# A change to a kernel

A Trainium2 kernel in Tile for eight cores. Each change is traced through the code before it is run; then its result is given, and at the end why.

## The inputs

From the reference program:

~~~python
kernel_name = 'mk_xattn_seq_d2_seqx_r8_7b0e6e'
~~~

The reference program's inputs, by name, type and shape, before any split over the cores:

~~~text
x: bfloat16 [16, 128, 256]
ctx_2048: bfloat16 [16, 128, 256]
L0_xattn_Wq: bfloat16 [16, 128]
L0_xattn_bq: bfloat16 [16]
L0_xattn_Wk: bfloat16 [16, 128]
L0_xattn_bk: bfloat16 [16]
L0_xattn_Wv: bfloat16 [128, 128]
L0_xattn_bv: bfloat16 [128]
L1_xattn_ln1_scale: bfloat16 [256]
L1_xattn_ln1_offset: bfloat16 [256]
L1_xattn_wq1: bfloat16 [256, 2048]
L1_xattn_bq1: bfloat16 [2048]
L1_xattn_wk1: bfloat16 [256, 2048]
L1_xattn_bk1: bfloat16 [2048]
L1_xattn_wv1: bfloat16 [256, 2048]
L1_xattn_bv1: bfloat16 [2048]
L1_xattn_wo1: bfloat16 [2048, 256]
L1_xattn_bo1: bfloat16 [256]
L1_xattn_bias_k1: bfloat16 [1, 1, 16, 128]
L1_xattn_bias_v1: bfloat16 [1, 1, 16, 128]
L1_xattn_ln2_scale: bfloat16 [256]
L1_xattn_ln2_offset: bfloat16 [256]
L1_xattn_wq2: bfloat16 [256, 2048]
L1_xattn_bq2: bfloat16 [2048]
L1_xattn_wk2: bfloat16 [256, 2048]
L1_xattn_bk2: bfloat16 [2048]
L1_xattn_wv2: bfloat16 [256, 2048]
L1_xattn_bv2: bfloat16 [2048]
L1_xattn_wo2: bfloat16 [2048, 256]
L1_xattn_bo2: bfloat16 [256]
L1_xattn_bias_k2: bfloat16 [1, 1, 16, 128]
L1_xattn_bias_v2: bfloat16 [1, 1, 16, 128]
L1_xattn_ln_mlp_scale: bfloat16 [256]
L1_xattn_ln_mlp_offset: bfloat16 [256]
L1_xattn_w_fc1: bfloat16 [256, 1024]
L1_xattn_b_fc1: bfloat16 [1024]
L1_xattn_w_fc2: bfloat16 [1024, 256]
L1_xattn_b_fc2: bfloat16 [256]
~~~

## The kernel

This version passes the check below.

~~~python
import concourse.bass as bass
from concourse import mybir
AF = mybir.ActivationFunctionType
AX = mybir.AxisListType
OP = mybir.AluOpType
F32 = mybir.dt.float32
BF = mybir.dt.bfloat16
ET = mybir.EngineType
ALL = ("core_a", "core_b", "hbm")
H = 16
CSCALE = 128.0 ** -0.5
def input_shard_spec():
    return {"x": (ALL, None, None), "ctx_2048": (ALL, None, None)}
def kernel(tc, ins, outs):
    nc = tc.nc
    out = outs[0]
    I = {k.replace("L1_xattn_", ""): v for k, v in ins.items()}
    with tc.sbuf_pool(name="wts", bufs=1) as W, tc.sbuf_pool(name="work", bufs=2) as S, \
            tc.psum_pool(name="psum", bufs=1) as P, \
            tc.manual_schedule(engines={ET.PE, ET.DVE, ET.Activation, ET.Pool}):
        BUFS = {"q": 1, "f": 2, "s": 2, "t": 1, "av": 1, "o": 1}
        def pf(name, tag):
            return P.tile([128, 512], F32, name=name, tag=tag, bufs=BUFS[tag])
        def pb(name, tag):
            return P.tile([128, 1024], BF, name=name, tag=tag, bufs=BUFS[tag])
        x1 = W.tile([128, 2, 256], BF, name="x1")
        cx = W.tile([128, 2, 256], BF, name="cx")
        wqk = W.tile([16, 2, 128], BF, name="wqk")
        wv0 = W.tile([128, 128], BF, name="wv0")
        bq0 = W.tile([16, 1], BF, name="bq0")
        nc.sync.dma_start(out=x1[:], in_=ins["x"][:, :, :].rearrange("b p d -> p b d"))
        nc.sync.dma_start(out=wqk[:, 0, :], in_=ins["L0_xattn_Wq"][:, :])
        nc.sync.dma_start(out=wqk[:, 1, :], in_=ins["L0_xattn_Wk"][:, :])
        nc.sync.dma_start(out=bq0[:], in_=ins["L0_xattn_bq"][:].unsqueeze(1))
        nc.sync.dma_start(out=cx[:], in_=ins["ctx_2048"][:, :, :].rearrange("b p d -> p b d"))
        wk, wv, wq, wo = {}, {}, {}, {}
        def cols(name, n=4):
            src = I[name][:, :].rearrange("(c p) f -> p c f", p=128)
            w = 2048 // n
            t = [W.tile([128, 2, w], BF, name=f"{name}_{j}") for j in range(n)]
            def ld(j):
                nc.sync.dma_start(out=t[j][:], in_=src[:, :, j * w:(j + 1) * w])
            def col(c, lo, hi):
                return t[lo // w][:, c, lo % w:(hi - 1) % w + 1]
            return col, ld
        def rows(name):
            t = [W.tile([128, 8, 256], BF, name=f"{name}_{j}") for j in range(2)]
            def ld(j):
                nc.sync.dma_start(out=t[j][:], in_=I[name][j * 1024:(j + 1) * 1024, :].rearrange("(h p) f -> p h f", p=128))
            return (lambda h: t[h // 8][:, h % 8, :]), ld
        wk[1], ldk = cols("wk1")
        wq[1], ldq = cols("wq1")
        wv[1], ldv = cols("wv1")
        wo[1], ldo = rows("wo1")
        ldk(0)
        nc.sync.dma_start(out=wv0[:], in_=ins["L0_xattn_Wv"][:, :])
        for j in range(1, 4):
            ldk(j)
        ldq(0)
        ldv(0)
        ldq(1)
        ldv(1)
        ldo(0)
        ldq(2)
        ldv(2)
        ldq(3)
        ldv(3)
        ldo(1)
        idb = W.tile([128, 128], BF, name="idb")
        zrow = W.tile([128, 512], BF, name="zrow")
        nc.vector.memset(zrow[:], 0.0)
        nc.vector.memset(idb[:], 0.0)
        nc.gpsimd.affine_select(out=idb[:], in_=idb[:], compare_op=OP.not_equal, fill=1.0, base=0,
                                pattern=[[-1, 128]], channel_multiplier=1)
        tab = W.tile([128, 1], F32, name="tab")
        nc.scalar.activation(tab[:], zrow[:, 0:1], AF.Exp)
        vec = {}
        VR = {1: 87, 2: 90}
        def load_vec(a, eng):
            vec[a] = W.tile([VR[a], 128], BF, name=f"vec{a}")
            def row(dst, n, src):
                eng.dma_start(out=vec[a][dst:dst + n, :], in_=src)
            def heads(nm):
                return I[f"{nm}{a}"][:].rearrange("(h k) -> h k", k=128)
            if a == 1:
                row(86, 1, ins["L0_xattn_bv"][:].unsqueeze(0))
            row(82, 2, I[f"ln{a}_scale"][:].rearrange("(h k) -> h k", k=128))
            row(84, 2, I[f"ln{a}_offset"][:].rearrange("(h k) -> h k", k=128))
            row(0, 16, heads("bq"))
            row(16, 16, heads("bk"))
            row(32, 16, I[f"bias_k{a}"][0, 0, :, :])
            row(48, 16, heads("bv"))
            row(64, 16, I[f"bias_v{a}"][0, 0, :, :])
            row(80, 2, heads("bo"))
            if a == 2:
                row(86, 2, I["ln_mlp_scale"][:].rearrange("(h k) -> h k", k=128))
                row(88, 2, I["ln_mlp_offset"][:].rearrange("(h k) -> h k", k=128))
        load_vec(1, nc.gpsimd)
        wk[2], ldk2 = cols("wk2", 2)
        wv[2], ldv2 = cols("wv2", 2)
        wq[2], ldq2 = cols("wq2", 2)
        wo[2], ldo2 = rows("wo2")
        wf1 = W.tile([128, 2, 1024], BF, name="wf1")
        wf2 = W.tile([128, 8, 256], BF, name="wf2")
        ldk2(0)
        load_vec(2, nc.sync)
        ldk2(1)
        for f in (ldv2, ldq2, ldo2):
            f(0)
            f(1)
        nc.sync.dma_start(out=wf1[:], in_=I["w_fc1"][:, :].rearrange("(c p) f -> p c f", p=128))
        nc.sync.dma_start(out=wf2[:], in_=I["w_fc2"][:, :].rearrange("(c p) f -> p c f", p=128))
        bf1 = W.tile([128, 1024], BF, name="bf1")
        bf2 = W.tile([128, 256], BF, name="bf2")
        ones = W.tile([128, 128], BF, name="ones")
        mhalf = W.tile([128, 1], F32, name="mhalf")
        nc.gpsimd.memset(mhalf[:], -0.5)
        wlp = []
        for b in range(2):
            t = W.tile([128, 128], BF, name=f"wlp{b}")
            nc.gpsimd.memset(t[:], 0.0)
            nc.gpsimd.memset(t[:, 16:17], 1.0)
            wlp.append(t)
        bvoT = {}
        for a in (1, 2):
            bvoT[a] = W.tile([128, 2, 128], BF, name=f"bvoT{a}")
            nc.gpsimd.memset(bvoT[a][:], 0.0)
        cxT = W.tile([128, 2, 2, 128], BF, name="cxT")
        kT, v, vT, prm, bvo = {}, {}, {}, {}, {}
        for a in (1, 2):
            kT[a] = W.tile([128, 16, 2, 129], BF, name=f"kT{a}")
            v[a] = W.tile([128, 2, 2048], BF, name=f"v{a}")
        def cp(eng, out_, in_):
            if eng == "v":
                nc.vector.tensor_copy(out_, in_)
            else:
                nc.scalar.copy(out_, in_)
        def prep_vec(a):
            tvp = pb(f"vecp{a}", "t")
            nc.tensor.transpose(tvp[:, 0:VR[a]], vec[a][:], idb[0:VR[a], 0:VR[a]])
            t = W.tile([128, VR[a]], F32, name=f"vT{a}")
            nc.vector.tensor_copy(t[:], tvp[:, 0:VR[a]])
            vT[a] = t
            lnp = W.tile([128, 4], F32, name=f"lnp{a}")
            nc.gpsimd.tensor_scalar(lnp[:], t[:, 82:86], CSCALE, None, op0=OP.mult)
            bqs = W.tile([128, 16], F32, name=f"bqs{a}")
            nc.gpsimd.tensor_scalar(bqs[:], t[:, 0:16], CSCALE, None, op0=OP.mult)
            for b in range(2):
                nc.gpsimd.tensor_tensor(kT[a][:, :, b, 128], t[:, 32:48], t[:, 16:32], op=OP.subtract)
            bvm = W.tile([128, 16, 2], BF, name=f"bvm{a}")
            nc.gpsimd.tensor_tensor(bvm[:, :, 0], t[:, 64:80], t[:, 48:64], op=OP.subtract)
            nc.gpsimd.tensor_copy(bvm[:, :, 1], t[:, 48:64])
            prm[a] = (lnp, bqs, bvm)
        def k_unit(a, g, eng="s"):
            ps = pf(f"kp{a}_{g}", "f")
            for j in range(2):
                h = g * 2 + j
                for c in range(2):
                    nc.tensor.matmul(ps[:, j * 256:(j + 1) * 256], lhsT=wk[a](c, h * 128, (h + 1) * 128),
                                     rhs=cxT[:, c, :, :].rearrange("p b t -> p (b t)"), start=(c == 0), stop=(c == 1))
            cp(eng, kT[a][:, g * 2:g * 2 + 2, :, 0:128], ps[:].rearrange("p (h b t) -> p h b t", h=2, b=2))
        def v_unit(a, b, j, eng="s"):
            ps = pf(f"vp{a}_{j}_{b}", "f")
            for c in range(2):
                nc.tensor.matmul(ps[:], lhsT=cxT[:, c, b, :], rhs=wv[a](c, j * 512, (j + 1) * 512), start=(c == 0), stop=(c == 1))
            cp(eng, v[a][:, b, j * 512:(j + 1) * 512], ps[:])
        def bvo_unit(a, eng=None):
            ps = pf(f"bvop{a}", "f")
            bvm = prm[a][2]
            for c in range(2):
                for h in range(H):
                    nc.tensor.matmul(ps[:, (c * 16 + h) * 2:(c * 16 + h) * 2 + 2], lhsT=wo[a](h)[:, c * 128:(c + 1) * 128],
                                     rhs=bvm[:, h, :], start=True, stop=True)
            t = bvoT[a]
            cst = W.tile([128, 2], F32, name=f"cst{a}")
            pv = ps[:, 0:64].rearrange("p (c h u) -> p c h u", c=2, h=16)
            nc.vector.tensor_reduce(cst[:], pv[:, :, :, 1], axis=AX.X, op=OP.add)
            nc.vector.tensor_copy(t[:, :, 0:16], pv[:, :, :, 0])
            nc.vector.tensor_tensor(t[:, :, 16], cst[:], vT[a][:, 80:82], op=OP.add)
            bvo[a] = (t, W.tile([128, 256], BF, name=f"bvo{a}"))
        def bvo_fin(a, eng=None):
            t, r = bvo[a]
            tpp = pb(f"bvotp{a}", "f")
            for c in range(2):
                nc.tensor.transpose(tpp[:, c * 128:(c + 1) * 128], t[:, c, :], idb[:])
            nc.vector.tensor_copy(r[:], tpp[:, 0:256])
        def ln_a(xin, nm):
            st = S.tile([128, 6], F32, name=f"bs_{nm}", tag="bs")
            nc.vector.bn_stats(st[:], xin[:])
            mv = S.tile([128, 2], F32, name=f"mv_{nm}", tag="mv")
            nc.vector.bn_aggr(mv[:], st[:])
            ve = S.tile([128, 1], F32, name=f"ve_{nm}", tag="ve")
            nc.vector.tensor_scalar(ve[:], mv[:, 1:2], 1e-5, None, op0=OP.add)
            rstd = S.tile([128, 1], F32, name=f"rstd_{nm}", tag="rstd")
            nc.gpsimd.tensor_tensor(rstd[:], ve[:], mhalf[:], op=OP.pow)
            return xin, mv, rstd, nm
        def ln_b(p):
            xin, mv, rstd, nm = p
            xh = S.tile([128, 256], BF, name=f"xh_{nm}", tag="xh")
            nc.vector.tensor_scalar(xh[:], xin[:], mv[:, 0:1], rstd[:], op0=OP.subtract, op1=OP.mult)
            return xh
        def ln_T(xh, sc, off, nm):
            tpp = pb(f"hTp_{nm}", "t")
            for c in range(2):
                nc.tensor.transpose(tpp[:, c * 128:(c + 1) * 128], xh[:, c * 128:(c + 1) * 128], idb[:])
            hT = S.tile([128, 2, 128], BF, name=f"hT_{nm}", tag="hT")
            nc.vector.tensor_scalar(hT[:, 0, :], tpp[:, 0:128], sc[:, 0:1], off[:, 0:1], op0=OP.mult, op1=OP.add)
            nc.scalar.activation(hT[:, 1, :], tpp[:, 128:256], AF.Identity, bias=off[:, 1:2], scale=sc[:, 1:2])
            return hT
        class St:
            pass
        def a_begin(a, b, hT, xin):
            s = St()
            s.a, s.b, s.hT, s.xin, s.nm_ = a, b, hT, xin, f"{a}{b}"
            s.qT = S.tile([128, 16, 128], BF, name=f"qT_{s.nm_}", tag="qT")
            s.nm = S.tile([128, 16], F32, name=f"nm_{s.nm_}", tag="nm")
            s.sm = S.tile([128, 16], F32, name=f"sm_{s.nm_}", tag="sm")
            s.rs = S.tile([128, 16], F32, name=f"rs_{s.nm_}", tag="rs")
            s.we = S.tile([128, 16, 129], BF, name=f"we_{s.nm_}", tag="we")
            s.w = S.tile([128, 16, 129], BF, name=f"w_{s.nm_}", tag="w")
            s.wT = S.tile([128, 17, 128], BF, name=f"wT_{s.nm_}", tag="wT")
            s.cT = S.tile([128, 16, 128], BF, name=f"cT_{s.nm_}", tag="cT")
            return s
        def stQ(s, g):
            ps = pf(f"qp_{s.nm_}_{g}", "q")
            for j in range(4):
                h = g * 4 + j
                for c in range(2):
                    nc.tensor.matmul(ps[:, j * 128:(j + 1) * 128], lhsT=wq[s.a](c, h * 128, (h + 1) * 128),
                                     rhs=s.hT[:, c, :], start=(c == 0), stop=(c == 1))
            nc.vector.tensor_tensor(s.qT[:, g * 4:(g + 1) * 4, :], ps[:].rearrange("p (h q) -> p h q", h=4),
                                    prm[s.a][1][:, g * 4:(g + 1) * 4].unsqueeze(2).to_broadcast([128, 4, 128]), op=OP.add)
        def stS(s, g):
            for u in range(2):
                h0 = g * 4 + u * 2
                sp = pf(f"sp_{s.nm_}_{h0}", "s")
                for j in range(2):
                    nc.tensor.matmul(sp[:, j * 129:(j + 1) * 129], lhsT=s.qT[:, h0 + j, :], rhs=kT[s.a][:, h0 + j, s.b, :],
                                     start=True, stop=True)
                nc.vector.tensor_reduce(s.nm[:, h0:h0 + 2], sp[:, 0:258].rearrange("p (h t) -> p h t", h=2), axis=AX.X,
                                        op=OP.max, negate=True)
                for j in range(2):
                    h = h0 + j
                    nc.scalar.activation(s.we[:, h, :], sp[:, j * 129:(j + 1) * 129], AF.Exp, bias=s.nm[:, h:h + 1], scale=1.0,
                                         accum_out=s.sm[:, h:h + 1])
        def stN(s, g, u):
            h0 = g * 4 + u * 2
            nc.vector.reciprocal(s.rs[:, h0:h0 + 2], s.sm[:, h0:h0 + 2])
            nc.gpsimd.tensor_tensor(s.w[:, h0:h0 + 2, :], s.we[:, h0:h0 + 2, :],
                                    s.rs[:, h0:h0 + 2].unsqueeze(2).to_broadcast([128, 2, 129]), op=OP.mult)
            if g == 3 and u == 1:
                nc.gpsimd.tensor_copy(wlp[s.b][:, 0:16], s.w[:, :, 128])
        def stT(s, g):
            tpp = pb(f"wTp_{s.nm_}_{g}", "t")
            n = 5 if g == 3 else 4
            for j in range(n):
                src = s.w[:, g * 4 + j, 0:128] if j < 4 else wlp[s.b][:]
                nc.tensor.transpose(tpp[:, j * 128:(j + 1) * 128], src, idb[:])
            nc.vector.tensor_copy(s.wT[:, g * 4:g * 4 + n, :].rearrange("p h q -> p (h q)"), tpp[:, 0:n * 128])
        def stA(s, g, eng="s"):
            ap = pf(f"ap_{s.nm_}_{g}", "av")
            for j in range(4):
                h = g * 4 + j
                nc.tensor.matmul(ap[:, j * 128:(j + 1) * 128], lhsT=v[s.a][:, s.b, h * 128:(h + 1) * 128], rhs=s.wT[:, h, :],
                                 start=True, stop=True)
            cp(eng, s.cT[:, g * 4:(g + 1) * 4, :].rearrange("p h q -> p (h q)"), ap[:])
        def stO(s, g):
            if g == 0:
                s.op = pf(f"op_{s.nm_}", "o")
            for j in range(4):
                h = g * 4 + j
                nc.tensor.matmul(s.op[:, 0:256], lhsT=s.cT[:, h, :], rhs=wo[s.a](h), start=(h == 0), stop=False)
            if g == 3:
                nc.tensor.matmul(s.op[:, 0:256], lhsT=s.wT[:, 16, :], rhs=bvo[s.a][1][:], start=False, stop=True)
        def stE(s):
            s.xo = W.tile([128, 256], F32, name=f"x_{s.nm_}")
            nc.vector.tensor_tensor(s.xo[:], s.op[:, 0:256], s.xin[:], op=OP.add)
            return s.xo
        mine = [W.tile([128, 256], BF, name=f"mine{b}") for b in range(2)]
        class M:
            pass
        def mlp1(b, m, hT):
            m.g = S.tile([128, 8, 128], BF, name=f"g_{b}", tag="g")
            for u in range(2):
                ps = pf(f"f1p_{b}_{u}", "f")
                for j in range(4):
                    f = u * 4 + j
                    nc.tensor.matmul(ps[:, j * 128:(j + 1) * 128], lhsT=bf1[:, f * 128:(f + 1) * 128], rhs=ones[:],
                                     start=True, stop=False)
                    for c in range(2):
                        nc.tensor.matmul(ps[:, j * 128:(j + 1) * 128], lhsT=wf1[:, c, f * 128:(f + 1) * 128], rhs=hT[:, c, :],
                                         start=False, stop=(c == 1))
                nc.scalar.activation(m.g[:, u * 4:(u + 1) * 4, :].rearrange("p h q -> p (h q)"), ps[:], AF.Gelu)
        def mlp2(b, m, xin):
            op = pf(f"f2p_{b}", "q")
            nc.tensor.matmul(op[:, 0:256], lhsT=ones[:], rhs=bf2[:], start=True, stop=False)
            for f in range(8):
                nc.tensor.matmul(op[:, 0:256], lhsT=m.g[:, f, :], rhs=wf2[:, f, :], start=False, stop=(f == 7))
            nc.vector.tensor_tensor(mine[b][:], op[:, 0:256], xin[:], op=OP.add)
        every = [W.tile([128, 8, 256], BF, name=f"every{b}") for b in range(2)]
        ov = out[:, :, :].rearrange("(r b) p d -> b p r d", b=2)
        def send(b):
            with tc.collective(replica_groups=[list(range(8))], shared_outs=[every[b][:]], sems=1) as cc:
                (recv,) = cc.sems
                cc.remote_dma_broadcast_einops(every[b][:], mine[b][:], remote_sem=recv, repeat="R p f -> S p R f")
                cc.wait_inc(recv, 16, acquire=[every[b][:]])
            nc.sync.dma_start(out=ov[b], in_=every[b][:])
        wp = pf("warm", "f")
        def warm(n, w=512):
            for _ in range(n):
                nc.tensor.matmul(wp[:, 0:w], lhsT=zrow[:, 0:128], rhs=zrow[:, 0:w], start=True, stop=True)
        warm(5)
        gp = pf("gp", "av")
        nc.tensor.matmul(gp[:, 0:128], lhsT=wqk[:, 0, :], rhs=wqk[:, 1, :], start=True, stop=True)
        nc.tensor.matmul(gp[:, 128:129], lhsT=wqk[:, 1, :], rhs=bq0[:], start=True, stop=True)
        G = W.tile([128, 128], BF, name="G")
        g0 = W.tile([128, 1], F32, name="g0")
        nc.vector.tensor_copy(G[:], gp[:, 0:128])
        nc.vector.tensor_copy(g0[:], gp[:, 128:129])
        yp = pf("yp", "q")
        y = W.tile([128, 2, 256], BF, name="y")
        for b in range(2):
            nc.tensor.matmul(yp[:, b * 256:(b + 1) * 256], lhsT=G[:], rhs=x1[:, b, :], start=True, stop=True)
        nc.vector.tensor_scalar(y[:, 0, :], yp[:, 0:256], g0[:], None, op0=OP.add)
        nc.scalar.activation(y[:, 1, :], yp[:, 256:512], AF.Identity, bias=g0[:], scale=1.0)
        tp = pb("cxTp", "t")
        for c in range(2):
            for b in range(2):
                nc.tensor.transpose(tp[:, (c * 2 + b) * 128:(c * 2 + b + 1) * 128], cx[:, b, c * 128:(c + 1) * 128], idb[:])
        nc.scalar.copy(cxT[:].rearrange("p c b t -> p (c b t)"), tp[:, 0:512])
        L = [St(), St()]
        def l0S(b):
            s = L[b]
            s.sp = pf(f"s0_{b}", "s")
            for n in range(2):
                nc.tensor.matmul(s.sp[:, n * 256:(n + 1) * 256], lhsT=y[:, b, n * 128:(n + 1) * 128], rhs=cx[:, b, :],
                                 start=True, stop=True)
            s.nm = S.tile([128, 2], F32, name=f"nm0_{b}", tag="nm0")
            nc.vector.tensor_reduce(s.nm[:], s.sp[:].rearrange("p (n m) -> p n m", n=2), axis=AX.X, op=OP.max, negate=True)
            s.sm = S.tile([128, 2], F32, name=f"sm0_{b}", tag="sm0")
            s.e = S.tile([128, 2, 256], BF, name=f"e0_{b}", tag="e0")
            for n in range(2):
                nc.scalar.activation(s.e[:, n, :], s.sp[:, n * 256:(n + 1) * 256], AF.Exp, bias=s.nm[:, n:n + 1], scale=1.0,
                                     accum_out=s.sm[:, n:n + 1])
        def l0N(b):
            s = L[b]
            rs = S.tile([128, 2], F32, name=f"rs0_{b}", tag="rs0")
            nc.vector.reciprocal(rs[:], s.sm[:])
            s.en = S.tile([128, 2, 256], BF, name=f"en0_{b}", tag="en0")
            for n in range(2):
                nc.vector.tensor_scalar(s.en[:, n, :], s.e[:, n, :], rs[:, n:n + 1], None, op0=OP.mult)
        def l0T(b):
            tpp = pb(f"a0T_{b}", "t")
            for m in range(2):
                for n in range(2):
                    nc.tensor.transpose(tpp[:, m * 256 + n * 128:m * 256 + (n + 1) * 128], L[b].en[:, n, m * 128:(m + 1) * 128], idb[:])
            L[b].aT = S.tile([128, 2, 256], BF, name=f"aT0_{b}", tag="aT0")
            nc.vector.tensor_copy(L[b].aT[:].rearrange("p m n -> p (m n)"), tpp[:, 0:512])
        def l0O(b):
            op = pf(f"o0_{b}", "o" if b == 0 else "av")
            for m in range(2):
                nc.tensor.matmul(op[:, 0:256], lhsT=v0[:, b, m, :], rhs=L[b].aT[:, m, :], start=(m == 0), stop=(m == 1))
            L[b].x = W.tile([128, 256], F32, name=f"xa_{b}")
            nc.vector.scalar_tensor_tensor(L[b].x[:], op[:, 0:256], vT[1][:, 86:87], x1[:, b, :], op0=OP.add, op1=OP.add)
            L[b].ln = ln_a(L[b].x, f"1{b}")
        l0S(0)
        l0S(1)
        k_unit(1, 0)
        tv = pb("wvTp", "q")
        nc.tensor.transpose(tv[:, 0:128], wv0[:], idb[:])
        wv0T = W.tile([128, 128], BF, name="wv0T")
        nc.vector.tensor_copy(wv0T[:], tv[:, 0:128])
        k_unit(1, 1)
        l0N(0)
        vp = pf("v0p", "av")
        for b in range(2):
            for m in range(2):
                nc.tensor.matmul(vp[:, (b * 2 + m) * 128:(b * 2 + m + 1) * 128], lhsT=cx[:, b, m * 128:(m + 1) * 128],
                                 rhs=wv0T[:], start=True, stop=True)
        v0 = W.tile([128, 2, 2, 128], BF, name="v0")
        nc.scalar.copy(v0[:].rearrange("p b m c -> p (b m c)"), vp[:])
        k_unit(1, 2)
        prep_vec(1)
        l0T(0)
        k_unit(1, 3)
        l0N(1)
        l0O(0)
        k_unit(1, 4)
        l0T(1)
        k_unit(1, 5)
        L[0].xh = ln_b(L[0].ln)
        l0O(1)
        k_unit(1, 6)
        att = {}
        p1 = prm[1][0]
        att[(1, 0)] = a_begin(1, 0, ln_T(L[0].xh, p1[:, 0:2], p1[:, 2:4], "10"), L[0].x)
        k_unit(1, 7)
        L[1].xh = ln_b(L[1].ln)
        nc.gpsimd.memset(bf1[:], 0.0)
        nc.gpsimd.memset(bf2[:], 0.0)
        nc.gpsimd.memset(ones[:], 0.0)
        nc.gpsimd.memset(ones[0:1, :], 1.0)
        nc.sync.dma_start(out=bf1[0:1, :], in_=I["b_fc1"][:].unsqueeze(0))
        nc.sync.dma_start(out=bf2[0:1, :], in_=I["b_fc2"][:].unsqueeze(0))
        def K(a, g):
            return lambda e: k_unit(a, g, e)
        def V(a, b, j):
            return lambda e: v_unit(a, b, j, e)
        fill = {0: [V(1, 0, 0), V(1, 0, 1)],
                1: [V(1, 0, 2), V(1, 0, 3)],
                2: [V(1, 1, 0), V(1, 1, 1)],
                3: [lambda e: bvo_unit(1), V(1, 1, 2)],
                4: [V(1, 1, 3), K(2, 0), lambda e: bvo_fin(1)],
                5: [K(2, 1), K(2, 2)],
                6: [K(2, 3), K(2, 4)],
                7: [K(2, 5)],
                8: [K(2, 6), K(2, 7)],
                9: [lambda e: bvo_unit(2), V(2, 0, 0)],
                10: [V(2, 0, 1), lambda e: bvo_fin(2)],
                11: [V(2, 0, 2), V(2, 0, 3)],
                12: [V(2, 1, 0)],
                13: [V(2, 1, 1)],
                14: [V(2, 1, 2)],
                15: [V(2, 1, 3)]}
        order = [(1, 0), (1, 1), (2, 0), (2, 1)]
        def step(i):
            return att[order[i // 4]], i % 4
        lnp_, lnx, mm = {}, {}, {}
        for i in range(18):
            fl = list(fill.get(i, []))
            if i >= 2:
                stT(*step(i - 2))
            if 1 <= i <= 16:
                stN(*step(i - 1), 0)
            if i < 16:
                stQ(*step(i))
            if 1 <= i <= 16:
                stN(*step(i - 1), 1)
            if i in (6, 10, 14):
                s = att[order[(i - 6) // 4]]
                lnp_[(s.a, s.b)] = ln_a(stE(s), f"{s.a + 1}{s.b}")
            if i == 4:
                prep_vec(2)
            if i == 16:
                gl = W.tile([128, 1], F32, name="gl")
                nc.scalar.activation(gl[:], att[(2, 1)].sm[:, 15:16], AF.Gelu)
                mm[0] = M()
                mlp1(0, mm[0], hT0)
            if fl:
                fl.pop(0)("v")
            if i >= 2:
                stA(*step(i - 2), "s" if i < 16 else "v")
            for f in fl:
                f("s")
            if i < 16:
                stS(*step(i))
            if i >= 2:
                stO(*step(i - 2))
            if i in (6, 10, 14):
                s = att[order[(i - 6) // 4]]
                lnx[(s.a, s.b)] = ln_b(lnp_[(s.a, s.b)])
            if i == 2:
                att[(1, 1)] = a_begin(1, 1, ln_T(L[1].xh, p1[:, 0:2], p1[:, 2:4], "11"), L[1].x)
            if i in (7, 11):
                b = (i - 7) // 4
                p2 = prm[2][0]
                att[(2, b)] = a_begin(2, b, ln_T(lnx[(1, b)], p2[:, 0:2], p2[:, 2:4], f"2{b}"), att[(1, b)].xo)
            if i == 15:
                hT0 = ln_T(lnx[(2, 0)], vT[2][:, 86:88], vT[2][:, 88:90], "30")
        s = att[(2, 1)]
        lx = ln_a(stE(s), "31")
        mlp2(0, mm[0], att[(2, 0)].xo)
        xh = ln_b(lx)
        send(0)
        hT1 = ln_T(xh, vT[2][:, 86:88], vT[2][:, 88:90], "31")
        mm[1] = M()
        mlp1(1, mm[1], hT1)
        mlp2(1, mm[1], s.xo)
        send(1)
~~~

## The check

Each version is built for the chip and then run in the instruction-level simulator with its race detector on. The run must end, and the outputs must be finite and agree with the reference within bounds. A version can fail by a data race, a semaphore race, a deadlock, NaN or inf, wrong values, a read of memory that it has not written, or a refusal by the build. The simulator fills memory that was never written with NaN and refuses most reads of bytes that still belong to an earlier tile. Tile gives a tile its slot at its first write; tiles of one tag take their slots in the order in which the code first writes them, while other ready work may be reordered; a deadlock over slots is found when the kernel is built. The race detector takes semaphore waits and drains, with what follows from them, as order. Queue order serves between TensorE's matmuls and transposes, except in the row-tile case below; on another engine it does not order a compute instruction's write after an earlier compute instruction's read, whatever the distance. It also counts as data races, when nothing orders them, two engines on one PSUM bank and 32-partition quadrant, reads included; two matmuls from different row tiles of one tiling mode into one bank and quadrant; and two Pool instructions in which different Q7 cores both read or both write the same 16 partitions, the cores being counted from each operand's start partition. A wait on an engine's compute instruction covers its earlier compute instructions. Most reads of SBUF or PSUM bytes last written under another tensor's name are refused, padding included.

## Change 1, to the kernel above

~~~diff
--- before.py
+++ after.py
@@ -113,8 +113,6 @@
         bf1 = W.tile([128, 1024], BF, name="bf1")
         bf2 = W.tile([128, 256], BF, name="bf2")
         ones = W.tile([128, 128], BF, name="ones")
-        mhalf = W.tile([128, 1], F32, name="mhalf")
-        nc.gpsimd.memset(mhalf[:], -0.5)
         wlp = []
         for b in range(2):
             t = W.tile([128, 128], BF, name=f"wlp{b}")
@@ -158,12 +156,12 @@
                 for c in range(2):
                     nc.tensor.matmul(ps[:, j * 256:(j + 1) * 256], lhsT=wk[a](c, h * 128, (h + 1) * 128),
                                      rhs=cxT[:, c, :, :].rearrange("p b t -> p (b t)"), start=(c == 0), stop=(c == 1))
-            cp(eng, kT[a][:, g * 2:g * 2 + 2, :, 0:128], ps[:].rearrange("p (h b t) -> p h b t", h=2, b=2))
+            return lambda: cp(eng, kT[a][:, g * 2:g * 2 + 2, :, 0:128], ps[:].rearrange("p (h b t) -> p h b t", h=2, b=2))
         def v_unit(a, b, j, eng="s"):
             ps = pf(f"vp{a}_{j}_{b}", "f")
             for c in range(2):
                 nc.tensor.matmul(ps[:], lhsT=cxT[:, c, b, :], rhs=wv[a](c, j * 512, (j + 1) * 512), start=(c == 0), stop=(c == 1))
-            cp(eng, v[a][:, b, j * 512:(j + 1) * 512], ps[:])
+            return lambda: cp(eng, v[a][:, b, j * 512:(j + 1) * 512], ps[:])
         def bvo_unit(a, eng=None):
             ps = pf(f"bvop{a}", "f")
             bvm = prm[a][2]
@@ -189,23 +187,24 @@
             nc.vector.bn_stats(st[:], xin[:])
             mv = S.tile([128, 2], F32, name=f"mv_{nm}", tag="mv")
             nc.vector.bn_aggr(mv[:], st[:])
-            ve = S.tile([128, 1], F32, name=f"ve_{nm}", tag="ve")
-            nc.vector.tensor_scalar(ve[:], mv[:, 1:2], 1e-5, None, op0=OP.add)
             rstd = S.tile([128, 1], F32, name=f"rstd_{nm}", tag="rstd")
-            nc.gpsimd.tensor_tensor(rstd[:], ve[:], mhalf[:], op=OP.pow)
+            nc.gpsimd.tensor_scalar(rstd[:], mv[:, 1:2], 1e-5, -0.5, op0=OP.add, op1=OP.pow)
             return xin, mv, rstd, nm
         def ln_b(p):
             xin, mv, rstd, nm = p
             xh = S.tile([128, 256], BF, name=f"xh_{nm}", tag="xh")
             nc.vector.tensor_scalar(xh[:], xin[:], mv[:, 0:1], rstd[:], op0=OP.subtract, op1=OP.mult)
             return xh
-        def ln_T(xh, sc, off, nm):
-            tpp = pb(f"hTp_{nm}", "t")
+        def ln_T(xh, sc, off, nm, act=False):
+            tpp = pb(f"hTp_{nm}", "f")
             for c in range(2):
                 nc.tensor.transpose(tpp[:, c * 128:(c + 1) * 128], xh[:, c * 128:(c + 1) * 128], idb[:])
             hT = S.tile([128, 2, 128], BF, name=f"hT_{nm}", tag="hT")
             nc.vector.tensor_scalar(hT[:, 0, :], tpp[:, 0:128], sc[:, 0:1], off[:, 0:1], op0=OP.mult, op1=OP.add)
-            nc.scalar.activation(hT[:, 1, :], tpp[:, 128:256], AF.Identity, bias=off[:, 1:2], scale=sc[:, 1:2])
+            if act:
+                nc.scalar.activation(hT[:, 1, :], tpp[:, 128:256], AF.Identity, bias=off[:, 1:2], scale=sc[:, 1:2])
+            else:
+                nc.vector.tensor_scalar(hT[:, 1, :], tpp[:, 128:256], sc[:, 1:2], off[:, 1:2], op0=OP.mult, op1=OP.add)
             return hT
         class St:
             pass
@@ -228,6 +227,9 @@
                 for c in range(2):
                     nc.tensor.matmul(ps[:, j * 128:(j + 1) * 128], lhsT=wq[s.a](c, h * 128, (h + 1) * 128),
                                      rhs=s.hT[:, c, :], start=(c == 0), stop=(c == 1))
+            s.qp = ps
+        def stQe(s, g):
+            ps = s.qp
             nc.vector.tensor_tensor(s.qT[:, g * 4:(g + 1) * 4, :], ps[:].rearrange("p (h q) -> p h q", h=4),
                                     prm[s.a][1][:, g * 4:(g + 1) * 4].unsqueeze(2).to_broadcast([128, 4, 128]), op=OP.add)
         def stS(s, g):
@@ -257,12 +259,15 @@
                 src = s.w[:, g * 4 + j, 0:128] if j < 4 else wlp[s.b][:]
                 nc.tensor.transpose(tpp[:, j * 128:(j + 1) * 128], src, idb[:])
             nc.vector.tensor_copy(s.wT[:, g * 4:g * 4 + n, :].rearrange("p h q -> p (h q)"), tpp[:, 0:n * 128])
-        def stA(s, g, eng="s"):
+        def stA(s, g):
             ap = pf(f"ap_{s.nm_}_{g}", "av")
             for j in range(4):
                 h = g * 4 + j
                 nc.tensor.matmul(ap[:, j * 128:(j + 1) * 128], lhsT=v[s.a][:, s.b, h * 128:(h + 1) * 128], rhs=s.wT[:, h, :],
                                  start=True, stop=True)
+            s.ap = ap
+        def stAe(s, g, eng="s"):
+            ap = s.ap
             cp(eng, s.cT[:, g * 4:(g + 1) * 4, :].rearrange("p h q -> p (h q)"), ap[:])
         def stO(s, g):
             if g == 0:
@@ -279,10 +284,12 @@
         mine = [W.tile([128, 256], BF, name=f"mine{b}") for b in range(2)]
         class M:
             pass
-        def mlp1(b, m, hT):
+        def mlp1a(b, m, hT):
             m.g = S.tile([128, 8, 128], BF, name=f"g_{b}", tag="g")
+            m.ps = []
             for u in range(2):
                 ps = pf(f"f1p_{b}_{u}", "f")
+                m.ps.append(ps)
                 for j in range(4):
                     f = u * 4 + j
                     nc.tensor.matmul(ps[:, j * 128:(j + 1) * 128], lhsT=bf1[:, f * 128:(f + 1) * 128], rhs=ones[:],
@@ -290,7 +297,9 @@
                     for c in range(2):
                         nc.tensor.matmul(ps[:, j * 128:(j + 1) * 128], lhsT=wf1[:, c, f * 128:(f + 1) * 128], rhs=hT[:, c, :],
                                          start=False, stop=(c == 1))
-                nc.scalar.activation(m.g[:, u * 4:(u + 1) * 4, :].rearrange("p h q -> p (h q)"), ps[:], AF.Gelu)
+        def mlp1b(m):
+            for u in range(2):
+                nc.scalar.activation(m.g[:, u * 4:(u + 1) * 4, :].rearrange("p h q -> p (h q)"), m.ps[u][:], AF.Gelu)
         def mlp2(b, m, xin):
             op = pf(f"f2p_{b}", "q")
             nc.tensor.matmul(op[:, 0:256], lhsT=ones[:], rhs=bf2[:], start=True, stop=False)
@@ -365,12 +374,12 @@
             L[b].ln = ln_a(L[b].x, f"1{b}")
         l0S(0)
         l0S(1)
-        k_unit(1, 0)
+        k_unit(1, 0)()
         tv = pb("wvTp", "q")
         nc.tensor.transpose(tv[:, 0:128], wv0[:], idb[:])
         wv0T = W.tile([128, 128], BF, name="wv0T")
         nc.vector.tensor_copy(wv0T[:], tv[:, 0:128])
-        k_unit(1, 1)
+        k_unit(1, 1)()
         l0N(0)
         vp = pf("v0p", "av")
         for b in range(2):
@@ -379,22 +388,22 @@
                                  rhs=wv0T[:], start=True, stop=True)
         v0 = W.tile([128, 2, 2, 128], BF, name="v0")
         nc.scalar.copy(v0[:].rearrange("p b m c -> p (b m c)"), vp[:])
-        k_unit(1, 2)
+        k_unit(1, 2)()
         prep_vec(1)
         l0T(0)
-        k_unit(1, 3)
+        k_unit(1, 3)()
         l0N(1)
         l0O(0)
-        k_unit(1, 4)
+        k_unit(1, 4)()
         l0T(1)
-        k_unit(1, 5)
+        k_unit(1, 5)()
         L[0].xh = ln_b(L[0].ln)
         l0O(1)
-        k_unit(1, 6)
+        k_unit(1, 6)()
         att = {}
         p1 = prm[1][0]
-        att[(1, 0)] = a_begin(1, 0, ln_T(L[0].xh, p1[:, 0:2], p1[:, 2:4], "10"), L[0].x)
-        k_unit(1, 7)
+        att[(1, 0)] = a_begin(1, 0, ln_T(L[0].xh, p1[:, 0:2], p1[:, 2:4], "10", True), L[0].x)
+        k_unit(1, 7)()
         L[1].xh = ln_b(L[1].ln)
         nc.gpsimd.memset(bf1[:], 0.0)
         nc.gpsimd.memset(bf2[:], 0.0)
@@ -409,71 +418,91 @@
         fill = {0: [V(1, 0, 0), V(1, 0, 1)],
                 1: [V(1, 0, 2), V(1, 0, 3)],
                 2: [V(1, 1, 0), V(1, 1, 1)],
-                3: [lambda e: bvo_unit(1), V(1, 1, 2)],
-                4: [V(1, 1, 3), K(2, 0), lambda e: bvo_fin(1)],
-                5: [K(2, 1), K(2, 2)],
-                6: [K(2, 3), K(2, 4)],
-                7: [K(2, 5)],
-                8: [K(2, 6), K(2, 7)],
-                9: [lambda e: bvo_unit(2), V(2, 0, 0)],
-                10: [V(2, 0, 1), lambda e: bvo_fin(2)],
-                11: [V(2, 0, 2), V(2, 0, 3)],
-                12: [V(2, 1, 0)],
-                13: [V(2, 1, 1)],
-                14: [V(2, 1, 2)],
-                15: [V(2, 1, 3)]}
+                3: [V(1, 1, 2), lambda e: bvo_unit(1)],
+                4: [V(1, 1, 3), lambda e: bvo_fin(1)],
+                5: [K(2, 0), K(2, 1)],
+                6: [K(2, 2), K(2, 3)],
+                7: [K(2, 4), K(2, 5), K(2, 6)],
+                8: [K(2, 7), V(2, 0, 0)],
+                9: [V(2, 0, 1), V(2, 0, 2)],
+                10: [V(2, 0, 3), lambda e: bvo_unit(2)],
+                11: [V(2, 1, 0), V(2, 1, 1), lambda e: bvo_fin(2)],
+                12: [V(2, 1, 2)],
+                13: [V(2, 1, 3)]}
         order = [(1, 0), (1, 1), (2, 0), (2, 1)]
         def step(i):
             return att[order[i // 4]], i % 4
-        lnp_, lnx, mm = {}, {}, {}
-        for i in range(18):
+        mm = {}
+        for i in range(19):
             fl = list(fill.get(i, []))
-            if i >= 2:
-                stT(*step(i - 2))
+            lnx = None
+            ev1 = None
+            late = i % 4 == 0 and i >= 8
+            if late and fl:
+                ev1 = fl.pop(0)("s")
+            if i < 16:
+                stQ(*step(i))
+            evx = []
+            while len(fl) > 1 or (fl and ev1 is None):
+                f = fl.pop(0)("s")
+                if ev1 is None:
+                    ev1 = f
+                elif f:
+                    evx.append(f)
+            if i == 16:
+                mm[0] = M()
+                mlp1a(0, mm[0], hT0)
+            if i == 18:
+                mlp2(0, mm[0], att[(2, 0)].xo)
+            if i >= 3:
+                stA(*step(i - 3))
+            if i in (7, 11, 15):
+                s = att[order[(i - 7) // 4]]
+                lnx = ln_a(stE(s), f"{s.a + 1}{s.b}")
             if 1 <= i <= 16:
                 stN(*step(i - 1), 0)
             if i < 16:
-                stQ(*step(i))
+                stQe(*step(i))
             if 1 <= i <= 16:
                 stN(*step(i - 1), 1)
-            if i in (6, 10, 14):
-                s = att[order[(i - 6) // 4]]
-                lnp_[(s.a, s.b)] = ln_a(stE(s), f"{s.a + 1}{s.b}")
-            if i == 4:
-                prep_vec(2)
+            if i >= 3:
+                stAe(*step(i - 3), "s" if i < 16 else "v")
+            if ev1:
+                ev1()
+            for f in evx:
+                f()
             if i == 16:
                 gl = W.tile([128, 1], F32, name="gl")
                 nc.scalar.activation(gl[:], att[(2, 1)].sm[:, 15:16], AF.Gelu)
-                mm[0] = M()
-                mlp1(0, mm[0], hT0)
-            if fl:
-                fl.pop(0)("v")
-            if i >= 2:
-                stA(*step(i - 2), "s" if i < 16 else "v")
-            for f in fl:
-                f("s")
+                mlp1b(mm[0])
+            if lnx:
+                xh = ln_b(lnx)
             if i < 16:
                 stS(*step(i))
-            if i >= 2:
-                stO(*step(i - 2))
-            if i in (6, 10, 14):
-                s = att[order[(i - 6) // 4]]
-                lnx[(s.a, s.b)] = ln_b(lnp_[(s.a, s.b)])
+            if i == 4:
+                prep_vec(2)
+            for f in fl:
+                e = f("v")
+                if e:
+                    e()
+            if i >= 3:
+                stO(*step(i - 3))
+            if 2 <= i < 18:
+                stT(*step(i - 2))
             if i == 2:
                 att[(1, 1)] = a_begin(1, 1, ln_T(L[1].xh, p1[:, 0:2], p1[:, 2:4], "11"), L[1].x)
             if i in (7, 11):
                 b = (i - 7) // 4
                 p2 = prm[2][0]
-                att[(2, b)] = a_begin(2, b, ln_T(lnx[(1, b)], p2[:, 0:2], p2[:, 2:4], f"2{b}"), att[(1, b)].xo)
+                att[(2, b)] = a_begin(2, b, ln_T(xh, p2[:, 0:2], p2[:, 2:4], f"2{b}"), att[(1, b)].xo)
             if i == 15:
-                hT0 = ln_T(lnx[(2, 0)], vT[2][:, 86:88], vT[2][:, 88:90], "30")
+                hT0 = ln_T(xh, vT[2][:, 86:88], vT[2][:, 88:90], "30")
         s = att[(2, 1)]
-        lx = ln_a(stE(s), "31")
-        mlp2(0, mm[0], att[(2, 0)].xo)
-        xh = ln_b(lx)
+        xh = ln_b(ln_a(stE(s), "31"))
         send(0)
-        hT1 = ln_T(xh, vT[2][:, 86:88], vT[2][:, 88:90], "31")
+        hT1 = ln_T(xh, vT[2][:, 86:88], vT[2][:, 88:90], "31", True)
         mm[1] = M()
-        mlp1(1, mm[1], hT1)
+        mlp1a(1, mm[1], hT1)
+        mlp1b(mm[1])
         mlp2(1, mm[1], s.xo)
         send(1)
~~~

### Trace

1. The diff in order:
- `mhalf` and its Pool memset are removed.
- `k_unit` and `v_unit` return their copy as a lambda.
- `ln_a` drops `ve`; `rstd` is now one Pool `tensor_scalar` with add, then pow.
- `ln_T` moves its PSUM tile from tag "t" to tag "f", and its second half goes to DVE unless `act` is set.
- `stQ`, `stA` and `mlp1` are split into a matmul part and an eviction part (tags "q", "av", "f").
- The pre-loop calls become `k_unit(1, n)()`.
- `fill` is redistributed. The loop runs 19 trips, `stA`/`stO` lag by 3, `stT` comes last at lag 2, and LN moves to trips 7, 11 and 15.
- The tail is reordered: `mlp2(0)` is at trip 18, followed by `send(0)`.

2. Names. `mhalf` was read only in the old `ln_a`, which no longer names it. `m.ps`, `s.qp` and `s.ap` are set in `mlp1a`, `stQ` and `stA`, before `mlp1b`, `stQe` and `stAe` of the same trip. `hT0` is set at i=15 and used at i=16. `xh` is set at 7, 11 and 15 by `if lnx:` before `ln_T` reads it in the same trip. Each returned lambda closes over the locals of its own call, so a later unit does not alter `ps` or `eng`.

3. Legality of `rstd`. `nc.gpsimd.tensor_scalar(rstd[:], mv[:, 1:2], 1e-5, -0.5, ...)` has SBUF fp32 operands [128,1], so Pool does not touch PSUM. The value is (var+1e-5)^-0.5, as before. Pool already ran `tensor_scalar` and, separately, `OP.pow`. The Trainium skill does not say whether pow is restricted in this form; no printed line bars it. DVE writes `mv` and Pool reads it, which is a tracked tile dependency.

4. `ln_T` in tag "f". `pb` makes [128,1024] bf16 = 2048 bytes, the same bank size as `pf`'s 512 fp32, and `bvo_fin` already used "f" this way. The DVE `tensor_scalar` has one PSUM tensor input, SBUF fp32 pointer scalars and SBUF bf16 output, the form the first half already had. With `act=True`, DVE and ACT both read one bank; they share one tile, and Tile serializes same-bank accesses of two engines within a tensor. The bank totals are unchanged: 1+2+2+1+1+1 = 8.

5. Can three "f" tiles be open before an eviction is issued?
- i=0: the first V becomes `ev1`, one entry stays in `fl`; that unit is written after `ev1()` and evicted at once by `e()`.
- i=7, three units: K4 goes to `ev1`; with two left K5 goes to `evx`; with one left the loop ends. Two tiles are open, and both copies precede K6. K6 is evicted on DVE, then `ln_T` takes "f".
- i=8 (late): K7 goes out before `stQ`; `V(2,0,0)` stays for later.
- i=11: V210 and V211 are open and evicted, then `bvo_fin(2)`, then `ln_T`.
- i=12: only V212, taken by the late branch. i=13: V213 is taken because `ev1 is None`.
- i=16: `mlp1a` opens two, with nothing else outstanding, and `mlp1b` reads both.

The maximum is two, equal to `bufs`. `bvo_unit` and `bvo_fin` return None, and `if e:` covers this. They are never popped first.

6. The other PSUM tags. "q": `stQ` opens and `stQe` closes within a trip; `mlp2(0)` at i=18 follows the last use at i=15. "av": `stA` and `stAe` share a trip. "t": `stT` contains its own DVE copy; at i=4 `prep_vec(2)` comes before `stT(2)` and copies out at once. "o": step 3's `stO` is at i=6, `stE` at i=7, and step 4's `stO` opens the next tile later in i=7. The pairs 10/11 and 14/15 repeat this; the last `stO` is i=18 and its `stE` follows the loop.

7. Does engine order form a cycle? Middle trip i=7:
- PE: stQ(7), K4, K5, stA(4), stS(7), K6, stO(4), stT(5), ln_T.
- DVE: stE, statistics, reciprocal, stQe, reciprocal, ln_b, the max reductions, K6 copy, wT copy, hT.
- ACT: cT copy, K4 and K5 copies, exps.
- Pool: rstd, then the two normalisations.

stS needs stQe, which needs stQ and the exps of trip 6. K6 needs ACT's K4 copy, which follows the cT copy from stA(4), earlier on PE; stA(4) needs wT from trip 6. ln_b needs rstd, first on Pool. stO(4) needs the cT copy. Every edge points to an earlier item.

Trips 16 to 18 drain stA/stO for 13, 14, 15 and stT for 14, 15; `2 <= i < 18` covers steps 0 to 15. No loop of waits appears.

8. Is every value written before its read?
- stA(0) at i=3 reads `wT` from i=2 and `V(1,0,0)` from i=0. stA(4) at 7 reads V(1,1,0) from i=2.
- stA(8) at 11 reads V(2,0,0) from 8; stA(9), (10), (11) at 12 to 14 read V from 9, 9 and 10. stA(12) at 15 reads i=11; stA(15) at 18 reads i=13.
- stS(8) at i=8 reads heads 0–3, K(2,0) and K(2,1), from i=5. stS(11) reads K6 (i=7) and K7 (i=8). Column 128 comes from `prep_vec(2)` at i=4, before them.
- `bvo[1]` ends at i=4 and is read at i=6; `bvo[2]` ends at i=11 and is read at i=14. Slot 16 of wT: `wlp` is written in stN at i=4, transposed at i=5, read at i=6.
- `prm[2]`, read at i=7 and 8, comes from i=4.

9. SBUF slots with `bufs=2`. For attention (2,0), qT is first written at i=8; (1,0)'s last read was stS(3) at i=3. wT is first written at i=10 against i=6, cT at i=11 against i=6. For (2,1), wT is first written at i=14 and (1,1)'s last read is stO(7) at i=10; cT at i=15 against i=10. hT_30 at i=15 takes the slot of hT_20, last read by stQ(11). hT_31 takes that of hT_21, read through i=15. No new tile waits on a reader behind it.

10. Race question: `wlp[b]` is overwritten by Pool at i=12, after its PE transpose at i=5; the access is on a named tile, so the dependency is recorded. New Pool operands all start at partition 0, so cores match. `mlp1a` keeps one open accumulation per bank at a time, since each j finishes before the next start=True. `mine[0]` is written by `mlp2(0)` at i=18 before `send(0)`.

11. Weighing. The riskiest accesses are the third "f" allocation at i=7, closed by `ev1()` and `for f in evx: f()` before the remaining unit, and the fused pow on Pool, which the printed lines leave plausible. No fault was found, so the forecast is a pass.

Verdict before the run: it passes the check (chance of passing: 84 in 100).

### Result

The version was refused by the build.

~~~text
AssertionError: tensor_scalar on nc.gpsimd: op0=add and op1=pow must each be one of bypass, add, subtract, mult, max, min, is_equal, is_gt, is_ge, is_le, is_lt, the Pool engine's TENSOR_SCALAR op set (neuron-cc: NCC_IXCG966 "Instruction engine check failed (Pool)"; a bit-vector op pair is a Vector-engine-only form there, NCC_IBIR766). not_equal and the bit-vector ops run on nc.vector.tensor_scalar; divide, pow, mod and abs_max on neither engine's tensor_scalar
~~~

## Trying a fix

The build refuses the Pool `tensor_scalar` whose pair is `op0=add`, `op1=pow`: add is in the printed set, pow is not, and the message says that pow runs on neither engine's `tensor_scalar`. The changed line in `ln_a`, `nc.gpsimd.tensor_scalar(rstd[:], mv[:, 1:2], 1e-5, -0.5, op0=OP.add, op1=OP.pow)`, is the only one with that pair. The passing kernel took the power by Pool `tensor_tensor` with a tile `mhalf` of -0.5, which the change removed. A repair can supply the exponent as a tensor again and take the power in that form. Moving the line to `nc.vector` would be refused too. The add may stay on Pool as a single-op `tensor_scalar`, so DVE still loses its `ve` instruction, as the change meant. No other `tensor_scalar` names pow.

~~~diff
--- before.py
+++ after.py
@@ -114,4 +114,6 @@
         bf2 = W.tile([128, 256], BF, name="bf2")
         ones = W.tile([128, 128], BF, name="ones")
+        mhalf = W.tile([128, 1], F32, name="mhalf")
+        nc.gpsimd.memset(mhalf[:], -0.5)
         wlp = []
         for b in range(2):
@@ -189,5 +191,7 @@
             nc.vector.bn_aggr(mv[:], st[:])
             rstd = S.tile([128, 1], F32, name=f"rstd_{nm}", tag="rstd")
-            nc.gpsimd.tensor_scalar(rstd[:], mv[:, 1:2], 1e-5, -0.5, op0=OP.add, op1=OP.pow)
+            ve = S.tile([128, 1], F32, name=f"ve_{nm}", tag="ve")
+            nc.gpsimd.tensor_scalar(ve[:], mv[:, 1:2], 1e-5, None, op0=OP.add)
+            nc.gpsimd.tensor_tensor(rstd[:], ve[:], mhalf[:], op=OP.pow)
             return xin, mv, rstd, nm
         def ln_b(p):
~~~

Both instructions have forms that the passing kernel built on Pool: `tensor_scalar` with one op, and `tensor_tensor` with pow. All operands are [128, 1] fp32 in SBUF and start at partition 0, so each core reads only its own partitions. The tiles `ve` and `mhalf` fitted before. In a trip both instructions precede the normalisations, so no wait turns back. What remains is a fault in the reordered loop that the refusal hid; the counts of open "f" tiles speak against one. Chance of passing: 86 in 100.

The patched version passed the check.

The run confirms that the build accepts the add and the power as two Pool instructions and that the rescheduled loop passes the check; the patched version was not run on a chip. The patch cures the fault. A repair need not take the power with a tensor exponent, though: for a reciprocal square root, the Trainium skill's page "ScalarE: Activation LUTs" names VectorE's reciprocal followed by a `Sqrt` ACTIVATE. That form was not tried here. The patch gives up the fused form: the `mhalf` memset and a separate power instruction are back, while DVE stays free of the add. No other printed place needs the mend.

## Why change 1 failed

What decides is the instruction together with its engine and each of its ops, not values, dependencies or order, and the refusal message is where the rule comes from. Before the change `ln_a` kept clear of it: DVE added 1e-5 into `ve`, and Pool took the power in `nc.gpsimd.tensor_tensor(rstd[:], ve[:], mhalf[:], op=OP.pow)`, whose exponent is a tile.

On a chip. The build refuses this version, so no program exists and nothing reaches a chip.

The trace in hindsight. Step 3 went wrong. It noted that "Pool already ran `tensor_scalar` and, separately, `OP.pow`", and added "no printed line bars it". Each half was known to work, and the combination was taken as legal because no rule against it was printed.

The kernel before the change gave the warning. Its Pool `tensor_scalar` calls in `prep_vec` use only `OP.mult`, while its `pow` reads a whole tile that is built just to hold an exponent. That suggests that the immediate form is unavailable, though it does not prove it.

Step 11 named the fused pow among the riskiest accesses and left it "plausible", yet still forecast a pass. The tag counts in steps 5 and 6 and the write-before-read trips in step 8 hold, and the patched version keeps that schedule.

To carry over. When a change folds an op into `nc.gpsimd.tensor_scalar`, check each ALU op against the set that this instruction allows on that engine; `pow` accepted in a Pool `tensor_tensor` does not make it legal there.
